# A change to a kernel

A Trainium2 kernel in raw Bass. Each change is traced through the code before it is run; then its result is given, and at the end why.

## The inputs

The reference program's inputs, by name, type and shape:

~~~text
x: float32 [32, 56, 512]
ctx_4096: float32 [32, 1500, 512]
L0_xattn_Wq: float32 [512, 512]
L0_xattn_bq: float32 [512]
L0_xattn_Wk: float32 [512, 512]
L0_xattn_bk: float32 [512]
L0_ffn_sign: float32 [512, 512]
L0_ffn_scale: float32 []
~~~

## The kernel

This version passes the check below. Parts that the changes do not touch are left out, as marked.

~~~python
from contextlib import ExitStack
import concourse.bass as bass
from concourse import mybir
F32 = mybir.dt.float32
F32R = mybir.dt.float32r
ALU = mybir.AluOpType
ACT = mybir.ActivationFunctionType
AX_X = mybir.AxisListType.X
HALF = 64
QUAD = 32
QUADS = 4
GROUPS = 3
AHEAD = 11
EARLY = 6
LOW = -1e30
def xattn_ffn_kernel(nc, x, ctx_in, Wq, bq, Wk, bk, sign, scale, out):
    B, T, D = x.shape
    S = ctx_in.shape[1]
    STEPS = B // 2
    C = D // 128
    J = D // QUAD
    KT_N = 12
    Q = S // KT_N
    KPG = KT_N // GROUPS
    GK = KPG * Q
    R = HALF + T
    SCALE = float(D) ** -0.5
    EPS = 1e-5
    MAIN = Q // 16 * 16
    REST = Q - (QUADS - 1) * QUAD
    GAPS = QUAD - REST
    assert Q * KT_N == S and 96 < Q < 128 and T <= HALF and STEPS % 2 == 0 and 6 <= AHEAD <= J
    x_v = x.rearrange("(n b) t d -> n b t d", b=2)
    out_v = out.rearrange("(n b) t d -> n b t d", b=2)
    ctx_rows = ctx_in.rearrange("b s d -> (b s) d")
    with ExitStack() as stack:
        def sb(name, shape):
            return stack.enter_context(nc.sbuf_tensor(name, shape, F32))
        def sb_r(name, shape):
            return stack.enter_context(nc.sbuf_tensor(name, shape, F32R))
        def pb(name, shape):
            return stack.enter_context(nc.psum_tensor(name, shape, F32))
        def sem(name):
            return stack.enter_context(nc.semaphore(name))
        keys = [sb(f"keys{i}", [128, 2, KT_N, D]) for i in range(2)]
        turned = sb("turned", [128, J, 2, KT_N, QUAD])
        wk = keys[1][:, 0, 0:C, :]
        wq = keys[1][:, 1, 0:C, :]
        wqk = sb("wqk", [128, C, D])
        qbias = sb("qbias", [128, C])
# ... lines 51 to 68 left out
        x_norm = sb("x_norm", [128, D])
        x_res = sb("x_res", [128, D])
        xn = sb("xn", [128, D])
        xn_turned = sb("xn_turned", [128, C, QUADS, QUAD])
        xnT = sb("xnT", [128, C, 2, T])
        crow = [sb(f"crow{i}", [128, 1]) for i in range(2)]
        qT = sb("qT", [128, QUADS, C, 2, T])
        gmax = sb("gmax", [128, QUADS])
        smax = sb("smax", [128, 1])
        cmax = sb("cmax", [128, 1])
        ebias = sb("ebias", [128, 1])
# ... lines 80 to 107 left out
        bank_b = pb("bank_b", [128, 512])
        bank_c = pb("bank_c", [128, 512])
# ... lines 110 to 115 left out
        x_norm_loaded = sem("x_norm_loaded")
# ... lines 117 to 138 left out
        turned_parts = sem("turned_parts")
        turned_ready = sem("turned_ready")
        turned_used = sem("turned_used")
        xstat_ready = sem("xstat_ready")
        xmv_ready = sem("xmv_ready")
        xvar_ready = sem("xvar_ready")
        xrstd_ready = sem("xrstd_ready")
        xn_ready = sem("xn_ready")
        xn_cleared = sem("xn_cleared")
        xn_turned_ready = sem("xn_turned_ready")
        x_spread = sem("x_spread")
        crow_ready = sem("crow_ready")
        xT_full = sem("xT_full")
        xT_copied = sem("xT_copied")
        q_full = sem("q_full")
        q_copied = sem("q_copied")
        first_q_full = sem("first_q_full")
        first_q_copied = sem("first_q_copied")
        first_q_spread_act = sem("first_q_spread_act")
        first_q_spread_dve = sem("first_q_spread_dve")
        q_spread_act = sem("q_spread_act")
        gmax_ready = sem("gmax_ready")
        smax_ready = sem("smax_ready")
        cmax_ready = sem("cmax_ready")
# ... lines 163 to 166 left out
        probsT_full = sem("probsT_full")
# ... lines 168 to 184 left out
        last_ffn_full = sem("last_ffn_full")
        last_ready = sem("last_ready")
        block = stack.enter_context(nc.Block())
        def over_steps(engine, step):
            step(0, 0, 0)
            step(1, 1, 0)
            with engine.Fori(0, STEPS // 2 - 3) as i:
                step(i * 2 + 2, 0, i + 1)
                step(i * 2 + 3, 1, i + 1)
            for p in range(STEPS - 4, STEPS):
                step(p, p % 2, p // 2)
        def is_first(p):
            return isinstance(p, int) and p == 0
        def is_second(p):
            return isinstance(p, int) and p == 1
        def is_last(p, back=0):
            return isinstance(p, int) and p >= STEPS - 1 - back
        @block.sync
        def _(sp):
            def load_keys(p, par, g, loaded=None):
                for b in range(2):
                    dst = keys[par][:, b, KPG * g:KPG * (g + 1), :].rearrange("q k d -> q (k d)")
                    at = p * (2 * S) + (b * S + g * GK)
                    if is_last(p) and b == 1 and g == GROUPS - 1:
                        src = ctx_rows[at:at + GK, :].rearrange("(q k) d -> q (k d)", k=KPG)
                        sp.dma_start(dst[0:MAIN], src[0:MAIN]).then_inc(keys_loaded[par], 16)
                        sp.dma_start(dst[MAIN:Q], src[MAIN:Q]).then_inc(keys_loaded[par], 16)
                    else:
                        src = ctx_rows[bass.ds(at, 128 * KPG), :].rearrange("(q k) d -> q (k d)", k=KPG)
                        sp.dma_start(dst, src).then_inc(loaded or keys_loaded[par], 16)
            def load_x(p, dst, loaded):
                src = x_v[bass.ds(p, 1)].rearrange("n b t d -> (n b) t d")
                for b in range(2):
                    sp.dma_start(dst[b * HALF:b * HALF + T, :], src[b]).then_inc(loaded, 16)
# ... lines 219 to 236 left out
            sp.wait_ge(acc_k_ready, C)
            sp.wait_ge(acc_q_ready, C)
            for g in range(GROUPS):
                load_keys(1, 1, g)
            def step(p, par, half):
                if not is_first(p):
                    sp.wait_ge(x1_ready, p)
                    load_x(p, x_res, x_res_loaded)
                if is_first(p):
                    sp.wait_ge(xn_ready, 2)
                    load_x(2, x_norm, x_norm_loaded)
                else:
                    sp.wait_ge(result_ready, p)
                    store(p - 1)
                if not (is_first(p) or is_last(p, 2)):
                    sp.wait_ge(xn_ready, p + 3)
                    load_x(p + 3, x_norm, x_norm_loaded)
                if not is_last(p, 1):
                    for g in range(GROUPS):
                        sp.wait_ge(attended_group, p * GROUPS + g + 1)
                        load_keys(p + 2, par, g)
                        if is_first(p) and g == 0:
                            sp.wait_ge(xn_ready, 3)
                            load_x(3, x_norm, x_norm_loaded)
            over_steps(sp, step)
            for h in range(2):
                cols = slice(h * D // 2, (h + 1) * D // 2)
                sp.wait_ge(last_ready, h + 1)
                for b in range(2):
                    sp.dma_start(out_v[STEPS - 1, b][:, cols],
# ... lines 267 to 269 left out
        def _(pool):
# ... lines 271 to 281 left out
            def x_rstd(p):
                pool.wait_ge(xmv_ready, p + 1)
                nc.gpsimd.tensor_tensor(xvar[0:R, :], xmv[0:R, 1:2], eps[0:R, :], ALU.add).then_inc(xvar_ready, 1)
                pool.wait_ge(xvar_ready, p + 1)
                nc.gpsimd.tensor_tensor(xrstd[0:R, :], xvar[0:R, :], minus_half[0:R, :],
                                        ALU.pow).then_inc(xrstd_ready, 1)
            def y_gain(p, par):
                pool.wait_ge(ymv_ready, p + 1)
                nc.gpsimd.tensor_tensor(yvar[0:R, :], ymv[0:R, 1:2], eps[0:R, :], ALU.add).then_inc(yvar_ready, 1)
                pool.wait_ge(yvar_ready, p + 1)
                nc.gpsimd.tensor_tensor(yrstd[0:R, :], yvar[0:R, :], minus_half[0:R, :],
                                        ALU.pow).then_inc(yrstd_ready, 1)
                if is_first(p):
                    pool.wait_ge(softplus_ready, 1)
                pool.wait_ge(yrstd_ready, p + 1)
                nc.gpsimd.tensor_tensor(ygain[par][0:R, :], yrstd[0:R, :], softplus[0:R, :],
                                        ALU.mult).then_inc(ygain_ready, 1)
            x_rstd(0)
            x_rstd(1)
            def step(p, par, half):
                if not is_first(p):
                    y_gain(p - 1, 1 - par)
                if not is_last(p, 1):
                    x_rstd(p + 2)
            over_steps(pool, step)
            y_gain(STEPS - 1, 1)
        @block.scalar
        def _(act):
            def copy(out_ap, in_ap):
                return nc.scalar.activation(out_ap, in_ap, ACT.Copy)
            def x_copy(p, bank):
                act.wait_ge(xT_full, p + 1)
                copy(xnT[:, :, :, :], bank[:, :].rearrange("p (c b h) -> p c b h", c=C, b=2)[
                    :, :, :, 0:T]).then_inc(xT_copied, 1)
            def x_to_quadrants(p):
                act.wait_ge(xn_turned_ready, p - 1)
                for i in range(QUADS):
                    b, t = i // 2, i % 2 * QUAD
                    n = min(QUAD, T - t)
                    for f in range(QUADS):
                        copy(xnT[QUAD * f:QUAD * (f + 1), :, b, t:t + n],
                             xn_turned[QUAD * i:QUAD * (i + 1), :, f, 0:n]).then_inc(x_spread, 1)
            def first_q_spread(yc):
                act.wait_ge(first_q_copied, yc + 1)
                for s in (1, 3):
                    for i in range(QUADS):
                        f = (i + s) % QUADS
                        copy(qT[QUAD * i:QUAD * (i + 1), s, yc, :, :],
                             qT[QUAD * f:QUAD * (f + 1), 0, yc, :, :]).then_inc(first_q_spread_act, 1)
            def q_spread_two(p):
                act.wait_ge(q_copied, p)
                for i in (0, 2):
                    f = (i + 2) % QUADS
                    copy(qT[QUAD * i:QUAD * (i + 2), 2, :, :, :],
                         qT[QUAD * f:QUAD * (f + 2), 0, :, :, :]).then_inc(q_spread_act, 1)
            def q_spread_odd(p):
                for s in (1, 3):
                    for i in range(QUADS):
                        f = (i + s) % QUADS
                        copy(qT[QUAD * i:QUAD * (i + 1), s, :, :, :],
                             qT[QUAD * f:QUAD * (f + 1), 0, :, :, :]).then_inc(q_spread_act, 1)
            def exps(p):
                act.wait_ge(ebias_ready, p + 1)
                for g in range(GROUPS):
                    nc.scalar.activation(
# ... lines 347 to 387 left out
            def step(p, par, half):
                if is_first(p):
                    x_copy(p + 1, bank_a)
                else:
                    y_to_quadrants(p - 1)
                    y_high(p - 1)
                exps(p)
                if not (is_first(p) or is_last(p)):
                    q_spread_two(p + 1)
                for g in range(GROUPS):
                    probs_copy(p, g)
                if is_first(p):
                    q_spread_two(p + 1)
                if not is_last(p):
                    q_spread_odd(p + 1)
                if not is_last(p, 1):
                    x_to_quadrants(p + 2)
            over_steps(act, step)
            for c in range(C):
                act.wait_ge(last_y_full, c + 1)
                copy(x1nT_high[:, c, :], scores[:, c, 0:R]).then_inc(last_high_ready, 1)
        @block.vector
        def _(dve):
            def turn(p, par, half, j):
                if not is_first(p):
                    dve.wait_ge(turned_used, (p - 1) * J + (j + 1))
                nc.vector.transpose(
                    turned[:, j, :, :, :].rearrange("p b k c -> p (b k) c"),
                    keys[par][:, :, :, QUAD * j:QUAD * (j + 1)].rearrange("p b k c -> p (b k) c")
                ).then_inc(turned_ready, 1)
            def turns(p, par, half, js):
                if js[0] == 0:
                    dve.wait_ge(keys_loaded[par], half * 96 + par * 96 + (16 if is_last(p) else 0))
                for j in js:
                    turn(p, par, half, j)
            def turn_thirds(g, n, j, done):
                ks = slice(KPG * g, KPG * (g + n))
                for b in range(2):
                    mm = nc.vector.transpose(turned[:, j, b, ks, :], keys[0][:, b, ks, QUAD * j:QUAD * (j + 1)])
                mm.then_inc(done, 1)
            def x_stats(p):
                dve.wait_ge(x_norm_loaded, p * 32 + 32)
                nc.vector.bn_stats(xstat[0:R, :], x_norm[0:R, :]).then_inc(xstat_ready, 1)
            def x_aggregate(p):
                nc.vector.bn_aggr(xmv[0:R, :], xstat[0:R, :]).then_inc(xmv_ready, 1)
            def x_normalise(p):
                dve.wait_ge(xrstd_ready, p + 1)
                if isinstance(p, int) and p <= 2:
                    dve.wait_ge(xT_full, p) if p else dve.wait_ge(xn_cleared, 1)
                else:
                    dve.wait_ge(xn_turned_ready, p - 2)
                nc.vector.tensor_scalar(xn[0:R, :], x_norm[0:R, :], xmv[0:R, 0:1], xrstd[0:R, :],
                                        ALU.subtract, ALU.mult).then_inc(xn_ready, 1)
            def x_turn(p):
                dve.wait_ge(xn_ready, p + 1)
                if not (isinstance(p, int) and p <= 2):
                    dve.wait_ge(x_spread, (p - 2) * (QUADS * QUADS))
                nc.vector.transpose(xn_turned[:, :, :, :].rearrange("p c f r -> p (c f) r"),
                                    xn[:, :].rearrange("p (c r) -> p c r", r=QUAD)).then_inc(xn_turned_ready, 1)
            FIRST_Q = (bank_c, attended, bank_a, bank_b)
            def first_q_add(yc):
                dve.wait_ge(first_q_full, yc + 1)
                if yc == 0:
                    dve.wait_ge(qbias_ready, 2)
                nc.vector.tensor_scalar(qT[:, 0, yc, :, :].rearrange("p b t -> p (b t)"), FIRST_Q[yc][:, 0:2 * T],
                                        qbias[:, yc:yc + 1], None, ALU.add).then_inc(first_q_copied, 1)
                dve.wait_ge(first_q_copied, yc + 1)
                for i in (0, 2):
                    f = (i + 2) % QUADS
                    nc.vector.tensor_copy(qT[QUAD * i:QUAD * (i + 2), 2, yc, :, :],
                                          qT[QUAD * f:QUAD * (f + 2), 0, yc, :, :]).then_inc(first_q_spread_dve, 1)
            def c_column(p, par, early=False):
                dve.wait_ge(xn_ready, p + 1)
                if not early:
                    dve.wait_ge(probsT_full, (p - 1) * GROUPS)
                nc.vector.tensor_tensor_reduce(out=cprod[0:R, :], in0=xn[0:R, :], in1=crep[0:R, :], scale=1.0,
                                               scalar=cconst[0:R, :], op0=ALU.mult, op1=ALU.add,
                                               accum_out=crow[par][0:R, :]).then_inc(crow_ready, 1)
            def q_add(p):
                dve.wait_ge(q_full, p)
                nc.vector.tensor_tensor(qT[:, 0, :, :, :].rearrange("p c b t -> p c (b t)"),
                                        bank_c[:, 0:C * 2 * T].rearrange("p (c n) -> p c n", c=C),
                                        qbias[:, :].rearrange("p (c o) -> p c o", o=1).to_broadcast([128, C, 2 * T]),
                                        ALU.add).then_inc(q_copied, 1)
            def softmax_bias(p, par):
                dve.wait_ge(turned_used, p * J + J)
                nc.vector.reduce_max(gmax[0:R, :], scores[0:R, :, 0:KT_N * QUAD], AX_X).then_inc(gmax_ready, 1)
                dve.wait_ge(gmax_ready, p + 1)
                nc.vector.reduce_max(smax[0:R, :], gmax[0:R, :], AX_X).then_inc(smax_ready, 1)
                dve.wait_ge(smax_ready, p + 1)
                dve.wait_ge(crow_ready, p + 1)
                nc.vector.tensor_tensor(cmax[0:R, :], smax[0:R, :], crow[par][0:R, :], ALU.add).then_inc(cmax_ready, 1)
                dve.wait_ge(cmax_ready, p + 1)
                nc.vector.tensor_tensor(ebias[0:R, :], crow[par][0:R, :], cmax[0:R, :],
                                        ALU.subtract).then_inc(ebias_ready, 1)
            def row_sums(p):
                dve.wait_ge(exp_ready, (p + 1) * GROUPS)
                nc.vector.reduce_sum(rsum[0:R, :], gsum[0:R, :], AX_X).then_inc(rsum_ready, 1)
                dve.wait_ge(rsum_ready, p + 1)
                nc.vector.reciprocal(rinv[0:R, :], rsum[0:R, :]).then_inc(rinv_ready, 1)
            def residual(p):
                dve.wait_ge(attended_group, p * GROUPS + GROUPS)
                dve.wait_ge(rinv_ready, p + 1)
                dve.wait_ge(x_res_loaded, p * 32 + 32)
                nc.vector.scalar_tensor_tensor(out=x1[0:R, :], in0=attended[0:R, :], scalar=rinv[0:R, :],
                                               in1=x_res[0:R, :], op0=ALU.mult, op1=ALU.add).then_inc(x1_ready, 1)
            def x1_stats(p):
                dve.wait_ge(x1_ready, p + 1)
                nc.vector.bn_stats(ystat[0:R, :], x1[0:R, :]).then_inc(ystat_ready, 1)
# ... lines 497 to 541 left out
            nc.vector.scalar_tensor_tensor(out=softplus[:], in0=gain, scalar=0.0, in1=glog[:],
                                           op0=ALU.max, op1=ALU.add).then_inc(softplus_ready, 1)
            dve.wait_ge(first_loaded[0], 32)
            for j in range(J):
                turn_thirds(0, 1, j, turned_parts)
            dve.wait_ge(qbias_full, 1)
            nc.vector.tensor_scalar(qbias[:], bank_b[:, 16:16 + C], SCALE, None, ALU.mult).then_inc(qbias_ready, 1)
            nc.vector.tensor_scalar(cconst[:], bank_b[:, 16 + C:17 + C], SCALE, None, ALU.mult).then_inc(qbias_ready, 1)
            dve.wait_ge(wqk_copied, C)
# ... lines 551 to 561 left out
                if j == 1:
                    for yc in range(EARLY // 2, C):
                        first_q_add(yc)
            for j in range(EARLY, J):
                turn_thirds(1, 2, j, turned_ready)
                if j == J - 4:
                    x_stats(1)
                    dve.wait_ge(xstat_ready, 2)
                if j == J - 3:
                    x_aggregate(1)
            dve.wait_ge(crep_ready, 1)
            c_column(0, 0, True)
            dve.wait_ge(crow_ready, 1)
            x_normalise(1)
            c_column(1, 1, True)
            def step(p, par, half):
                first, last = is_first(p), is_last(p)
                if not first:
                    residual(p - 1)
                    x1_stats(p - 1)
# ... lines 582 to 584 left out
                    x1_centre(p - 1)
                    x1_turn(p - 1)
                    turns(p, par, half, range(AHEAD + 1, J - 1))
                    if not is_last(p, 1):
                        x_stats(p + 2)
                        dve.wait_ge(xstat_ready, p + 3)
                    turns(p, par, half, (J - 1,))
                    if not is_last(p, 1):
                        x_aggregate(p + 2)
                    y_low(p - 1)
                softmax_bias(p, par)
                if not (first or is_last(p, 1)):
                    x_normalise(p + 2)
                    x_turn(p + 2)
                if first:
                    dve.wait_ge(signs_high_ready, C)
                    for c in range(C):
                        nc.vector.tensor_tensor(signs_low[:, c, :], signs[c][:, :], signs_high[:, c, :].bitcast(F32),
                                                ALU.subtract).then_inc(signs_split, 1)
                nxt = (p + 1, 1 - par, half + par)
                if not last:
                    q_add(p + 1)
                if not (first or last):
                    turns(*nxt, (0, 1))
                if not first:
# ... lines 610 to 612 left out
                    turns(*nxt, (0, 1, 2, 3))
                elif not last:
                    turns(*nxt, (2, 3))
                if first:
                    x_stats(2)
                    dve.wait_ge(xstat_ready, 3)
                if not last:
                    turns(*nxt, (4,))
                if first:
                    x_aggregate(2)
                if not last:
                    turns(*nxt, (5, 6))
                if first:
                    x_normalise(2)
                    x_turn(2)
                if not last:
                    turns(*nxt, (7,))
                if not is_last(p, 1):
                    c_column(p + 2, par)
                if not last:
                    turns(*nxt, range(8, AHEAD))
            over_steps(dve, step)
            p = STEPS - 1
            residual(p)
            x1_stats(p)
# ... lines 638 to 646 left out
            for h in range(2):
                cols = slice(h * D // 2, (h + 1) * D // 2)
                dve.wait_ge(last_ffn_full, h + 1)
                nc.vector.scalar_tensor_tensor(out=result[0:R, cols], in0=(bank_a, bank_c)[h][0:R, 0:D // 2],
                                               scalar=ygain[1][0:R, :], in1=x1[0:R, cols],
                                               op0=ALU.mult, op1=ALU.add).then_inc(last_ready, 1)
        @block.tensor
        def _(pe):
            def transpose_x(p, bank):
                pe.wait_ge(xn_ready, p + 1)
                for c in range(C):
                    mm = pe.transpose(bank[:, c * 128:c * 128 + R], xn[0:R, c * 128:(c + 1) * 128], ident[0:R, 0:R])
                mm.then_inc(xT_full, 1)
            def queries(p):
                if is_second(p):
                    pe.wait_ge(xT_copied, 2)
                else:
                    pe.wait_ge(x_spread, (p - 1) * (QUADS * QUADS))
                for yc in range(C):
                    for xc in range(C):
                        mm = pe.matmul(bank_c[:, yc * 2 * T:(yc + 1) * 2 * T], wqk[:, xc, yc * 128:(yc + 1) * 128],
                                       xnT[:, xc, :, :], start=(xc == 0), stop=(xc == C - 1))
                mm.then_inc(q_full, 1)
            def first_queries():
                pe.wait_ge(xT_copied, 1)
                for yc, bank in enumerate((bank_c, attended, bank_a, bank_b)):
                    if yc == C - 1:
                        pe.wait_ge(qbias_ready, 2)
                    for xc in range(C):
                        mm = pe.matmul(bank[:, 0:2 * T], wqk[:, xc, yc * 128:(yc + 1) * 128], xnT[:, xc, :, :],
                                       start=(xc == 0), stop=(xc == C - 1))
                    mm.then_inc(first_q_full, 1)
            def transpose_probs(p):
                for g in range(GROUPS):
                    bank = (bank_b[:, :], scores[:, 0, :], scores[:, 1, :])[g]
                    pe.wait_ge(exp_ready, p * GROUPS + (1 if g == 0 else GROUPS))
                    for k in range(KPG):
                        mm = pe.transpose(bank[0:Q, k * R:(k + 1) * R], probs[0:R, KPG * g + k, 0:Q], ident[0:R, 0:R])
                    mm.then_inc(probsT_full, 1)
            def attend(p, par):
# ... lines 687 to 690 left out
                for g in range(GROUPS):
# ... lines 692 to 694 left out
                    for k in range(KPG * g, KPG * (g + 1)):
                        for b in range(2):
                            mm = pe.matmul(attended[b * HALF:b * HALF + T, :], probsT[0:Q, k, b * HALF:b * HALF + T],
                                           keys[par][0:Q, b, k, :], start=(k == 0), stop=(k == KT_N - 1))
                    mm.then_inc(attended_group, 1)
            def score(p):
                if is_first(p):
                    pe.wait_ge(turned_parts, J + EARLY)
                else:
                    pe.wait_ge(q_spread_act, p * 10)
                if not is_first(p):
                    pe.wait_ge(exp_ready, p * GROUPS)
                for j in range(J):
# ... lines 708 to 711 left out
                    for i in range(QUADS):
                        n = REST if i == QUADS - 1 else QUAD
                        rows = slice(QUAD * i, QUAD * (i + 1))
                        columns = scores[:, i, 0:KT_N * QUAD].rearrange("p (k c) -> p k c", c=QUAD)
                        for b in range(2):
                            mm = pe.matmul(columns[b * HALF:b * HALF + T, :, 0:n],
                                           qT[rows, (j - i) % QUADS, j // QUADS, b, :],
                                           turned[rows, j, b, :, 0:n], start=(j == 0), stop=(j == J - 1))
                    mm.then_inc(turned_used, 1)
            def feed_forward(p):
                pe.wait_ge(y_high_ready, p + 1)
                if is_first(p):
                    pe.wait_ge(signs_split, C)
                for c in range(C):
                    pe.matmul(bank_a[0:R, :], x1nT_high[:, c, :], signs_high[:, c, :], start=(c == 0), stop=False)
                    pe.matmul(bank_a[0:R, :], x1nT_high[:, c, :], signs_low[:, c, :], start=False, stop=False)
                pe.wait_ge(y_low_ready, p + 1)
                for c in range(C):
                    mm = pe.matmul(bank_a[0:R, :], x1nT_low[:, c, :], signs_high[:, c, :], start=False,
                                   stop=(c == C - 1))
                mm.then_inc(ffn_full, 1)
# ... lines 733 to 760 left out
            def step(p, par, half):
                first, last = is_first(p), is_last(p)
                score(p)
                if first:
                    transpose_x(1, bank_a)
                if not last:
                    queries(p + 1)
                if not first:
                    feed_forward(p - 1)
                transpose_probs(p)
                attend(p, par)
            over_steps(pe, step)
            p = STEPS - 1
            keep_warm(bank_b, 9, ident)
            pe.wait_ge(x1n_ready, p + 1)
# ... lines 776 to 790 left out
_INS = ["x", "ctx_4096", "L0_xattn_Wq", "L0_xattn_bq", "L0_xattn_Wk", "L0_xattn_bk", "L0_ffn_sign", "L0_ffn_scale"]
def kernel(**inputs):
# ... lines 793 to 798 left out
    for name in _INS:
# ... lines 800 to 803 left out
        args.append(nc.dram_tensor(f"in_{name}", a.shape, _mybir.dt.from_np(a.dtype), kind="ExternalInput").ap())
    args.append(nc.dram_tensor("out_0", inputs["x"].shape, _mybir.dt.from_np(_np.dtype("float32")),
# ... lines 806 to 810 left out
~~~

## The check

Each version is built for the chip and then run in the instruction-level simulator with its race detector on. The run must end, and the outputs must be finite and agree with the reference within bounds. A version can fail by a data race, a semaphore race, a deadlock, NaN or inf, wrong values, a read of memory that it has not written, or a refusal by the build. The simulator fills memory that was never written with NaN and refuses most reads of bytes that still belong to an earlier tile.

## Change 1, to the kernel above

~~~diff
--- before.py
+++ after.py
@@ -10,6 +10,8 @@
 QUAD = 32
 QUADS = 4
 GROUPS = 3
+SLOTS = 12
+RING = 4
 AHEAD = 11
 EARLY = 6
 LOW = -1e30
@@ -29,7 +31,7 @@
     MAIN = Q // 16 * 16
     REST = Q - (QUADS - 1) * QUAD
     GAPS = QUAD - REST
-    assert Q * KT_N == S and 96 < Q < 128 and T <= HALF and STEPS % 2 == 0 and 6 <= AHEAD <= J
+    assert Q * KT_N == S and 96 < Q < 128 and T <= HALF and STEPS % 2 == 0 and 6 <= AHEAD <= SLOTS < J
     x_v = x.rearrange("(n b) t d -> n b t d", b=2)
     out_v = out.rearrange("(n b) t d -> n b t d", b=2)
     ctx_rows = ctx_in.rearrange("b s d -> (b s) d")
@@ -43,7 +45,7 @@
         def sem(name):
             return stack.enter_context(nc.semaphore(name))
         keys = [sb(f"keys{i}", [128, 2, KT_N, D]) for i in range(2)]
-        turned = sb("turned", [128, J, 2, KT_N, QUAD])
+        turned = sb("turned", [128, SLOTS, 2, KT_N, QUAD])
         wk = keys[1][:, 0, 0:C, :]
         wq = keys[1][:, 1, 0:C, :]
         wqk = sb("wqk", [128, C, D])
@@ -70,9 +72,10 @@
         x_res = sb("x_res", [128, D])
         xn = sb("xn", [128, D])
         xn_turned = sb("xn_turned", [128, C, QUADS, QUAD])
-        xnT = sb("xnT", [128, C, 2, T])
-        crow = [sb(f"crow{i}", [128, 1]) for i in range(2)]
-        qT = sb("qT", [128, QUADS, C, 2, T])
+        xnT = sb("xnT", [128, RING, C, 2, T])
+        queries_of = sb("queries_of", [128, RING, C, 2, T])
+        crow = [sb(f"crow{i}", [128, 1]) for i in range(RING)]
+        qT = sb("qT", [128, QUADS - 1, C, 2, T])
         gmax = sb("gmax", [128, QUADS])
         smax = sb("smax", [128, 1])
         cmax = sb("cmax", [128, 1])
@@ -185,20 +188,22 @@
         last_ffn_full = sem("last_ffn_full")
         last_ready = sem("last_ready")
         block = stack.enter_context(nc.Block())
-        def over_steps(engine, step):
-            step(0, 0, 0)
-            step(1, 1, 0)
-            with engine.Fori(0, STEPS // 2 - 3) as i:
-                step(i * 2 + 2, 0, i + 1)
-                step(i * 2 + 3, 1, i + 1)
-            for p in range(STEPS - 4, STEPS):
-                step(p, p % 2, p // 2)
+        def place(u):
+            return (u + 1) % RING
+        PE_X = (0, 1, 3, 5)
+        TURNED_X = [u for u in range(2, STEPS) if u not in PE_X]
+        def pe_x_count(u):
+            return PE_X.index(u) + 1
+        def turned_x_count(u):
+            return TURNED_X.index(u) + 1
+        def q_count(p):
+            return p + 1 if p < 2 else p + 2
         def is_first(p):
-            return isinstance(p, int) and p == 0
-        def is_second(p):
-            return isinstance(p, int) and p == 1
+            return p == 0
         def is_last(p, back=0):
-            return isinstance(p, int) and p >= STEPS - 1 - back
+            return p >= STEPS - 1 - back
+        def x_of(p):
+            return ([2], [3, 4], [5, 6])[p] if p < 3 else [p + 4] if p < STEPS - 4 else []
         @block.sync
         def _(sp):
             def load_keys(p, par, g, loaded=None):
@@ -238,27 +243,28 @@
             sp.wait_ge(acc_q_ready, C)
             for g in range(GROUPS):
                 load_keys(1, 1, g)
+            def next_x(u):
+                sp.wait_ge(xn_ready, u)
+                load_x(u, x_norm, x_norm_loaded)
             def step(p, par, half):
                 if not is_first(p):
                     sp.wait_ge(x1_ready, p)
                     load_x(p, x_res, x_res_loaded)
-                if is_first(p):
-                    sp.wait_ge(xn_ready, 2)
-                    load_x(2, x_norm, x_norm_loaded)
-                else:
+                if p < 3:
+                    next_x(2 * p + 2)
+                if not is_first(p):
                     sp.wait_ge(result_ready, p)
                     store(p - 1)
-                if not (is_first(p) or is_last(p, 2)):
-                    sp.wait_ge(xn_ready, p + 3)
-                    load_x(p + 3, x_norm, x_norm_loaded)
+                if 3 <= p < STEPS - 5:
+                    next_x(p + 5)
                 if not is_last(p, 1):
                     for g in range(GROUPS):
                         sp.wait_ge(attended_group, p * GROUPS + g + 1)
                         load_keys(p + 2, par, g)
-                        if is_first(p) and g == 0:
-                            sp.wait_ge(xn_ready, 3)
-                            load_x(3, x_norm, x_norm_loaded)
-            over_steps(sp, step)
+                        if p < 3 and g == (0 if is_first(p) else 1):
+                            next_x(2 * p + 3)
+            for p in range(STEPS):
+                step(p, p % 2, p // 2)
             for h in range(2):
                 cols = slice(h * D // 2, (h + 1) * D // 2)
                 sp.wait_ge(last_ready, h + 1)
@@ -301,45 +307,46 @@
             def step(p, par, half):
                 if not is_first(p):
                     y_gain(p - 1, 1 - par)
-                if not is_last(p, 1):
-                    x_rstd(p + 2)
-            over_steps(pool, step)
+                for u in x_of(p):
+                    x_rstd(u)
+            for p in range(STEPS):
+                step(p, p % 2, p // 2)
             y_gain(STEPS - 1, 1)
         @block.scalar
         def _(act):
             def copy(out_ap, in_ap):
                 return nc.scalar.activation(out_ap, in_ap, ACT.Copy)
-            def x_copy(p, bank):
-                act.wait_ge(xT_full, p + 1)
-                copy(xnT[:, :, :, :], bank[:, :].rearrange("p (c b h) -> p c b h", c=C, b=2)[
+            def x_copy(u, bank):
+                act.wait_ge(xT_full, pe_x_count(u))
+                copy(xnT[:, place(u), :, :, :], bank[:, :].rearrange("p (c b h) -> p c b h", c=C, b=2)[
                     :, :, :, 0:T]).then_inc(xT_copied, 1)
-            def x_to_quadrants(p):
-                act.wait_ge(xn_turned_ready, p - 1)
+            def x_to_quadrants(u):
+                act.wait_ge(xn_turned_ready, turned_x_count(u))
                 for i in range(QUADS):
                     b, t = i // 2, i % 2 * QUAD
                     n = min(QUAD, T - t)
                     for f in range(QUADS):
-                        copy(xnT[QUAD * f:QUAD * (f + 1), :, b, t:t + n],
+                        copy(xnT[QUAD * f:QUAD * (f + 1), place(u), :, b, t:t + n],
                              xn_turned[QUAD * i:QUAD * (i + 1), :, f, 0:n]).then_inc(x_spread, 1)
             def first_q_spread(yc):
                 act.wait_ge(first_q_copied, yc + 1)
                 for s in (1, 3):
                     for i in range(QUADS):
                         f = (i + s) % QUADS
-                        copy(qT[QUAD * i:QUAD * (i + 1), s, yc, :, :],
-                             qT[QUAD * f:QUAD * (f + 1), 0, yc, :, :]).then_inc(first_q_spread_act, 1)
-            def q_spread_two(p):
-                act.wait_ge(q_copied, p)
+                        copy(qT[QUAD * i:QUAD * (i + 1), s - 1, yc, :, :],
+                             queries_of[QUAD * f:QUAD * (f + 1), place(0), yc, :, :]).then_inc(first_q_spread_act, 1)
+            def q_spread_two(u):
+                act.wait_ge(q_copied, q_count(u - 1))
                 for i in (0, 2):
                     f = (i + 2) % QUADS
-                    copy(qT[QUAD * i:QUAD * (i + 2), 2, :, :, :],
-                         qT[QUAD * f:QUAD * (f + 2), 0, :, :, :]).then_inc(q_spread_act, 1)
-            def q_spread_odd(p):
+                    copy(qT[QUAD * i:QUAD * (i + 2), 1, :, :, :],
+                         queries_of[QUAD * f:QUAD * (f + 2), place(u), :, :, :]).then_inc(q_spread_act, 1)
+            def q_spread_odd(u):
                 for s in (1, 3):
                     for i in range(QUADS):
                         f = (i + s) % QUADS
-                        copy(qT[QUAD * i:QUAD * (i + 1), s, :, :, :],
-                             qT[QUAD * f:QUAD * (f + 1), 0, :, :, :]).then_inc(q_spread_act, 1)
+                        copy(qT[QUAD * i:QUAD * (i + 1), s - 1, :, :, :],
+                             queries_of[QUAD * f:QUAD * (f + 1), place(u), :, :, :]).then_inc(q_spread_act, 1)
             def exps(p):
                 act.wait_ge(ebias_ready, p + 1)
                 for g in range(GROUPS):
@@ -398,21 +405,26 @@
                     probs_copy(p, g)
                 if is_first(p):
                     q_spread_two(p + 1)
+                if p in (1, 2):
+                    x_copy(2 * p + 1, bank_c)
                 if not is_last(p):
                     q_spread_odd(p + 1)
-                if not is_last(p, 1):
-                    x_to_quadrants(p + 2)
-            over_steps(act, step)
+                if x_of(p):
+                    x_to_quadrants(x_of(p)[-1])
+            for p in range(STEPS):
+                step(p, p % 2, p // 2)
             for c in range(C):
                 act.wait_ge(last_y_full, c + 1)
                 copy(x1nT_high[:, c, :], scores[:, c, 0:R]).then_inc(last_high_ready, 1)
         @block.vector
         def _(dve):
             def turn(p, par, half, j):
-                if not is_first(p):
-                    dve.wait_ge(turned_used, (p - 1) * J + (j + 1))
+                if j >= SLOTS:
+                    dve.wait_ge(turned_used, p * J + j - SLOTS + 1)
+                elif not is_first(p):
+                    dve.wait_ge(turned_used, (p - 1) * J + (j + SLOTS if j < J - SLOTS else j) + 1)
                 nc.vector.transpose(
-                    turned[:, j, :, :, :].rearrange("p b k c -> p (b k) c"),
+                    turned[:, j % SLOTS, :, :, :].rearrange("p b k c -> p (b k) c"),
                     keys[par][:, :, :, QUAD * j:QUAD * (j + 1)].rearrange("p b k c -> p (b k) c")
                 ).then_inc(turned_ready, 1)
             def turns(p, par, half, js):
@@ -430,18 +442,20 @@
                 nc.vector.bn_stats(xstat[0:R, :], x_norm[0:R, :]).then_inc(xstat_ready, 1)
             def x_aggregate(p):
                 nc.vector.bn_aggr(xmv[0:R, :], xstat[0:R, :]).then_inc(xmv_ready, 1)
-            def x_normalise(p):
-                dve.wait_ge(xrstd_ready, p + 1)
-                if isinstance(p, int) and p <= 2:
-                    dve.wait_ge(xT_full, p) if p else dve.wait_ge(xn_cleared, 1)
+            def x_normalise(u):
+                dve.wait_ge(xrstd_ready, u + 1)
+                if is_first(u):
+                    dve.wait_ge(xn_cleared, 1)
+                elif u - 1 in PE_X:
+                    dve.wait_ge(xT_full, pe_x_count(u - 1))
                 else:
-                    dve.wait_ge(xn_turned_ready, p - 2)
+                    dve.wait_ge(xn_turned_ready, turned_x_count(u - 1))
                 nc.vector.tensor_scalar(xn[0:R, :], x_norm[0:R, :], xmv[0:R, 0:1], xrstd[0:R, :],
                                         ALU.subtract, ALU.mult).then_inc(xn_ready, 1)
-            def x_turn(p):
-                dve.wait_ge(xn_ready, p + 1)
-                if not (isinstance(p, int) and p <= 2):
-                    dve.wait_ge(x_spread, (p - 2) * (QUADS * QUADS))
+            def x_turn(u):
+                dve.wait_ge(xn_ready, u + 1)
+                if turned_x_count(u) > 1:
+                    dve.wait_ge(x_spread, (turned_x_count(u) - 1) * (QUADS * QUADS))
                 nc.vector.transpose(xn_turned[:, :, :, :].rearrange("p c f r -> p (c f) r"),
                                     xn[:, :].rearrange("p (c r) -> p c r", r=QUAD)).then_inc(xn_turned_ready, 1)
             FIRST_Q = (bank_c, attended, bank_a, bank_b)
@@ -449,26 +463,27 @@
                 dve.wait_ge(first_q_full, yc + 1)
                 if yc == 0:
                     dve.wait_ge(qbias_ready, 2)
-                nc.vector.tensor_scalar(qT[:, 0, yc, :, :].rearrange("p b t -> p (b t)"), FIRST_Q[yc][:, 0:2 * T],
+                nc.vector.tensor_scalar(queries_of[:, place(0), yc, :, :].rearrange("p b t -> p (b t)"), FIRST_Q[yc][:, 0:2 * T],
                                         qbias[:, yc:yc + 1], None, ALU.add).then_inc(first_q_copied, 1)
                 dve.wait_ge(first_q_copied, yc + 1)
                 for i in (0, 2):
                     f = (i + 2) % QUADS
-                    nc.vector.tensor_copy(qT[QUAD * i:QUAD * (i + 2), 2, yc, :, :],
-                                          qT[QUAD * f:QUAD * (f + 2), 0, yc, :, :]).then_inc(first_q_spread_dve, 1)
-            def c_column(p, par, early=False):
-                dve.wait_ge(xn_ready, p + 1)
-                if not early:
-                    dve.wait_ge(probsT_full, (p - 1) * GROUPS)
+                    nc.vector.tensor_copy(qT[QUAD * i:QUAD * (i + 2), 1, yc, :, :],
+                                          queries_of[QUAD * f:QUAD * (f + 2), place(0), yc, :, :]).then_inc(first_q_spread_dve, 1)
+            def c_column(u, p=None):
+                dve.wait_ge(xn_ready, u + 1)
+                if p is not None:
+                    dve.wait_ge(probsT_full, (p + 1) * GROUPS)
                 nc.vector.tensor_tensor_reduce(out=cprod[0:R, :], in0=xn[0:R, :], in1=crep[0:R, :], scale=1.0,
                                                scalar=cconst[0:R, :], op0=ALU.mult, op1=ALU.add,
-                                               accum_out=crow[par][0:R, :]).then_inc(crow_ready, 1)
-            def q_add(p):
-                dve.wait_ge(q_full, p)
-                nc.vector.tensor_tensor(qT[:, 0, :, :, :].rearrange("p c b t -> p c (b t)"),
-                                        bank_c[:, 0:C * 2 * T].rearrange("p (c n) -> p c n", c=C),
-                                        qbias[:, :].rearrange("p (c o) -> p c o", o=1).to_broadcast([128, C, 2 * T]),
-                                        ALU.add).then_inc(q_copied, 1)
+                                               accum_out=crow[u % RING][0:R, :]).then_inc(crow_ready, 1)
+            def q_add(full, bank, u, n, y0, y1):
+                dve.wait_ge(q_full, full)
+                nc.vector.tensor_tensor(
+                    queries_of[:, place(u):place(u) + n, y0:y1, :, :].rearrange("p n c b t -> p c n (b t)"),
+                    bank[:, 0:(y1 - y0) * n * 2 * T].rearrange("p (c n m) -> p c n m", n=n, m=2 * T),
+                    qbias[:, y0:y1].rearrange("p (c n o) -> p c n o", n=1, o=1).to_broadcast([128, y1 - y0, n, 2 * T]),
+                    ALU.add).then_inc(q_copied, 1)
             def softmax_bias(p, par):
                 dve.wait_ge(turned_used, p * J + J)
                 nc.vector.reduce_max(gmax[0:R, :], scores[0:R, :, 0:KT_N * QUAD], AX_X).then_inc(gmax_ready, 1)
@@ -476,9 +491,9 @@
                 nc.vector.reduce_max(smax[0:R, :], gmax[0:R, :], AX_X).then_inc(smax_ready, 1)
                 dve.wait_ge(smax_ready, p + 1)
                 dve.wait_ge(crow_ready, p + 1)
-                nc.vector.tensor_tensor(cmax[0:R, :], smax[0:R, :], crow[par][0:R, :], ALU.add).then_inc(cmax_ready, 1)
+                nc.vector.tensor_tensor(cmax[0:R, :], smax[0:R, :], crow[p % RING][0:R, :], ALU.add).then_inc(cmax_ready, 1)
                 dve.wait_ge(cmax_ready, p + 1)
-                nc.vector.tensor_tensor(ebias[0:R, :], crow[par][0:R, :], cmax[0:R, :],
+                nc.vector.tensor_tensor(ebias[0:R, :], crow[p % RING][0:R, :], cmax[0:R, :],
                                         ALU.subtract).then_inc(ebias_ready, 1)
             def row_sums(p):
                 dve.wait_ge(exp_ready, (p + 1) * GROUPS)
@@ -542,7 +557,7 @@
             nc.vector.scalar_tensor_tensor(out=softplus[:], in0=gain, scalar=0.0, in1=glog[:],
                                            op0=ALU.max, op1=ALU.add).then_inc(softplus_ready, 1)
             dve.wait_ge(first_loaded[0], 32)
-            for j in range(J):
+            for j in range(SLOTS):
                 turn_thirds(0, 1, j, turned_parts)
             dve.wait_ge(qbias_full, 1)
             nc.vector.tensor_scalar(qbias[:], bank_b[:, 16:16 + C], SCALE, None, ALU.mult).then_inc(qbias_ready, 1)
@@ -562,20 +577,21 @@
                 if j == 1:
                     for yc in range(EARLY // 2, C):
                         first_q_add(yc)
-            for j in range(EARLY, J):
+            for j in range(EARLY, SLOTS):
                 turn_thirds(1, 2, j, turned_ready)
-                if j == J - 4:
-                    x_stats(1)
-                    dve.wait_ge(xstat_ready, 2)
-                if j == J - 3:
-                    x_aggregate(1)
+            x_stats(1)
+            dve.wait_ge(xstat_ready, 2)
+            turn(0, 0, 0, SLOTS)
+            x_aggregate(1)
+            for j in range(SLOTS + 1, J):
+                turn(0, 0, 0, j)
             dve.wait_ge(crep_ready, 1)
-            c_column(0, 0, True)
+            c_column(0)
             dve.wait_ge(crow_ready, 1)
             x_normalise(1)
-            c_column(1, 1, True)
+            c_column(1)
             def step(p, par, half):
-                first, last = is_first(p), is_last(p)
+                first, last, ahead = is_first(p), is_last(p), x_of(p)
                 if not first:
                     residual(p - 1)
                     x1_stats(p - 1)
@@ -585,25 +601,33 @@
                     x1_centre(p - 1)
                     x1_turn(p - 1)
                     turns(p, par, half, range(AHEAD + 1, J - 1))
-                    if not is_last(p, 1):
-                        x_stats(p + 2)
-                        dve.wait_ge(xstat_ready, p + 3)
+                    if ahead:
+                        x_stats(ahead[0])
+                        dve.wait_ge(xstat_ready, ahead[0] + 1)
                     turns(p, par, half, (J - 1,))
-                    if not is_last(p, 1):
-                        x_aggregate(p + 2)
+                    if ahead:
+                        x_aggregate(ahead[0])
                     y_low(p - 1)
                 softmax_bias(p, par)
-                if not (first or is_last(p, 1)):
-                    x_normalise(p + 2)
-                    x_turn(p + 2)
+                if ahead and not first:
+                    x_normalise(ahead[0])
+                    if len(ahead) == 1:
+                        x_turn(ahead[0])
                 if first:
                     dve.wait_ge(signs_high_ready, C)
                     for c in range(C):
                         nc.vector.tensor_tensor(signs_low[:, c, :], signs[c][:, :], signs_high[:, c, :].bitcast(F32),
                                                 ALU.subtract).then_inc(signs_split, 1)
                 nxt = (p + 1, 1 - par, half + par)
-                if not last:
-                    q_add(p + 1)
+                if p < 2:
+                    q_add(q_count(p), bank_c, p + 1, 1, 0, C)
+                elif p == 2:
+                    q_add(q_count(p) - 1, bank_c, 3, 2, 0, C // 2)
+                    q_add(q_count(p), bank_b, 3, 2, C // 2, C)
+                elif not last:
+                    u = p + p % 2 + 1
+                    half_c = (1 - p % 2) * C // 2
+                    q_add(q_count(p), bank_c, u, min(2, STEPS - u), half_c, half_c + C // 2)
                 if not (first or last):
                     turns(*nxt, (0, 1))
                 if not first:
@@ -613,25 +637,29 @@
                     turns(*nxt, (0, 1, 2, 3))
                 elif not last:
                     turns(*nxt, (2, 3))
-                if first:
-                    x_stats(2)
-                    dve.wait_ge(xstat_ready, 3)
+                x_late = 2 if first else ahead[1] if len(ahead) > 1 else None
+                if x_late:
+                    x_stats(x_late)
+                    dve.wait_ge(xstat_ready, x_late + 1)
                 if not last:
                     turns(*nxt, (4,))
-                if first:
-                    x_aggregate(2)
+                if x_late:
+                    x_aggregate(x_late)
+                if len(ahead) > 1:
+                    c_column(ahead[0], p)
                 if not last:
                     turns(*nxt, (5, 6))
-                if first:
-                    x_normalise(2)
-                    x_turn(2)
+                if x_late:
+                    x_normalise(x_late)
+                    x_turn(x_late)
                 if not last:
                     turns(*nxt, (7,))
-                if not is_last(p, 1):
-                    c_column(p + 2, par)
+                if ahead:
+                    c_column(ahead[-1], p)
                 if not last:
                     turns(*nxt, range(8, AHEAD))
-            over_steps(dve, step)
+            for p in range(STEPS):
+                step(p, p % 2, p // 2)
             p = STEPS - 1
             residual(p)
             x1_stats(p)
@@ -652,20 +680,22 @@
                                                op0=ALU.mult, op1=ALU.add).then_inc(last_ready, 1)
         @block.tensor
         def _(pe):
-            def transpose_x(p, bank):
-                pe.wait_ge(xn_ready, p + 1)
+            def transpose_x(u, bank):
+                pe.wait_ge(xn_ready, u + 1)
                 for c in range(C):
                     mm = pe.transpose(bank[:, c * 128:c * 128 + R], xn[0:R, c * 128:(c + 1) * 128], ident[0:R, 0:R])
                 mm.then_inc(xT_full, 1)
-            def queries(p):
-                if is_second(p):
-                    pe.wait_ge(xT_copied, 2)
-                else:
-                    pe.wait_ge(x_spread, (p - 1) * (QUADS * QUADS))
-                for yc in range(C):
+            def queries(bank, u, n, y0, y1):
+                for v in range(u, u + n):
+                    if v in PE_X:
+                        pe.wait_ge(xT_copied, pe_x_count(v))
+                    else:
+                        pe.wait_ge(x_spread, turned_x_count(v) * (QUADS * QUADS))
+                for yc in range(y0, y1):
                     for xc in range(C):
-                        mm = pe.matmul(bank_c[:, yc * 2 * T:(yc + 1) * 2 * T], wqk[:, xc, yc * 128:(yc + 1) * 128],
-                                       xnT[:, xc, :, :], start=(xc == 0), stop=(xc == C - 1))
+                        mm = pe.matmul(bank[:, (yc - y0) * n * 2 * T:(yc - y0 + 1) * n * 2 * T],
+                                       wqk[:, xc, yc * 128:(yc + 1) * 128], xnT[:, place(u):place(u) + n, xc, :, :],
+                                       start=(xc == 0), stop=(xc == C - 1))
                 mm.then_inc(q_full, 1)
             def first_queries():
                 pe.wait_ge(xT_copied, 1)
@@ -673,8 +703,8 @@
                     if yc == C - 1:
                         pe.wait_ge(qbias_ready, 2)
                     for xc in range(C):
-                        mm = pe.matmul(bank[:, 0:2 * T], wqk[:, xc, yc * 128:(yc + 1) * 128], xnT[:, xc, :, :],
-                                       start=(xc == 0), stop=(xc == C - 1))
+                        mm = pe.matmul(bank[:, 0:2 * T], wqk[:, xc, yc * 128:(yc + 1) * 128],
+                                       xnT[:, place(0), xc, :, :], start=(xc == 0), stop=(xc == C - 1))
                     mm.then_inc(first_q_full, 1)
             def transpose_probs(p):
                 for g in range(GROUPS):
@@ -699,7 +729,7 @@
                     mm.then_inc(attended_group, 1)
             def score(p):
                 if is_first(p):
-                    pe.wait_ge(turned_parts, J + EARLY)
+                    pe.wait_ge(turned_parts, SLOTS + EARLY)
                 else:
                     pe.wait_ge(q_spread_act, p * 10)
                 if not is_first(p):
@@ -714,9 +744,12 @@
                         rows = slice(QUAD * i, QUAD * (i + 1))
                         columns = scores[:, i, 0:KT_N * QUAD].rearrange("p (k c) -> p k c", c=QUAD)
                         for b in range(2):
-                            mm = pe.matmul(columns[b * HALF:b * HALF + T, :, 0:n],
-                                           qT[rows, (j - i) % QUADS, j // QUADS, b, :],
-                                           turned[rows, j, b, :, 0:n], start=(j == 0), stop=(j == J - 1))
+                            if j % QUADS == i:
+                                q = queries_of[rows, place(p), j // QUADS, b, :]
+                            else:
+                                q = qT[rows, (j - i) % QUADS - 1, j // QUADS, b, :]
+                            mm = pe.matmul(columns[b * HALF:b * HALF + T, :, 0:n], q,
+                                           turned[rows, j % SLOTS, b, :, 0:n], start=(j == 0), stop=(j == J - 1))
                     mm.then_inc(turned_used, 1)
             def feed_forward(p):
                 pe.wait_ge(y_high_ready, p + 1)
@@ -763,13 +796,24 @@
                 score(p)
                 if first:
                     transpose_x(1, bank_a)
-                if not last:
-                    queries(p + 1)
+                if p < 2:
+                    queries(bank_c, p + 1, 1, 0, C)
+                elif p == 2:
+                    queries(bank_c, 3, 2, 0, C // 2)
+                    queries(bank_b, 3, 2, C // 2, C)
+                elif not last:
+                    u = p + p % 2 + 1
+                    half_c = (1 - p % 2) * C // 2
+                    queries(bank_c, u, min(2, STEPS - u), half_c, half_c + C // 2)
                 if not first:
                     feed_forward(p - 1)
+                if p in (1, 2):
+                    pe.wait_ge(q_copied, q_count(p))
+                    transpose_x(2 * p + 1, bank_c)
                 transpose_probs(p)
                 attend(p, par)
-            over_steps(pe, step)
+            for p in range(STEPS):
+                step(p, p % 2, p // 2)
             p = STEPS - 1
             keep_warm(bank_b, 9, ident)
             pe.wait_ge(x1n_ready, p + 1)
~~~

### Trace

1. Hunks in order.
 - Constants: SLOTS=12, RING=4, and a new assert.
 - SBUF: `turned` has 12 slots, `xnT` and new `queries_of` have 4 places, `crow` has 4 tiles, `qT` has 3 shifts.
 - Loops: `over_steps` is replaced by Python loops. `place`, `PE_X`, `TURNED_X`, `q_count` and `x_of` are new.
 - sync: `next_x` schedules `x_norm` loads.
 - gpsimd: `x_rstd` follows `x_of`.
 - scalar: places and counts for `xT_copied`, `x_spread`, `q_spread_act`, plus an `x_copy` from `bank_c` at p=1,2.
 - vector: ring waits in `turn`, changed `x_normalise`, `x_turn`, `c_column`, `q_add`, and a second x in steps 1 and 2.
 - tensor: paired queries in `bank_c`/`bank_b`, `transpose_x(3)` and `transpose_x(5)` in `bank_c`, score operands.

2. Space and shapes. Four first-query banks and `C - 1` imply C=4, J=16. `turned` loses 4·2·12·32·4 = 12288 bytes per partition. The x and query buffers gain 3+4-1 = 6 places of 32T bytes, at most 12288 for T=64. Two extra `crow` columns are tiny. A paired output is 2·2·2T = 8T columns, at most 512, so it stays in one bank. `q_add` has three free dimensions (c, n, m), which fits the 3-D patterns of tensor_tensor. One PSUM input is used.

3. Does a transpose overwrite a live `turned` slot? For j=12, p=0, slot 0 waits `turned_used` 1, the end of score(0) at j=0. For p=1, j=0 the wait is 13, covering old j=12 in slot 0; j=4 waits 5; j=12 waits 17. For a middle p=5, j=15 waits 84, which is score(5) at j=3. Step 0 gives `turned_parts` 12+6 = 18, and for j from EARLY on `turned_ready` gets 6+4 = 10, equal to the former J-EARLY. Score's exact `turned_ready` wait is left out. The ring closes on the printed counts.

4. Is an x or query place reused early? place(0..6) = 1,2,3,0,1,2,3. Steps 0 and 1 query 1 and 2, step 2 queries 3 and 4, steps 3 and 4 query halves of 5 and 6, steps 5 and 6 halves of 7 and 8. x7 is written to place 0 in ACT step 3, after `q_spread_two(4)` waited `q_copied` 5; queries(3,4) finished in step 2. x9 goes to place 2 in step 5, after both reads of x5. An odd u gives place 0 or 2, so the slice never wraps. At the last pair u=STEPS-1 and n=1. `queries_of` places 0 and 1 are rewritten in step 5, after score(4). These accesses are ordered.

5. Counts: `q_full` and `q_copied` reach 1, 2, then 3 and 4 in step 2, then 5. `q_count` gives 1,2,4,5. `TURNED_X` is 2,4,6,7,8, so the `x_spread` waits are 16,32,48,64. `PE_X` counts 0,1,3,5 as 1..4. ACT copies x3 in step 1 and x5 in step 2, matching `xT_full` 3 and 4.

6. Banks. `transpose_x(3, bank_c)` waits `q_copied` 2, after the previous `q_add`. The next `queries(bank_c,3,2,...)` waits `xT_copied` 3, so `x_copy` has read. In step 2 `bank_b` is written by queries, read by the second `q_add`, and reused by `transpose_probs(2)` after the `q_copied` 4 wait. The earlier probabilities copy is ordered by waits in attend, which are partly left out. No collision is visible.

7. Can the new waits cycle? In step 1 DVE normalises x3 before `q_add`; PE can then pass `q_copied` 2 and `xn_ready` 4. SP's `next_x(4)` waits `xn_ready` 4 before `result_ready` 1. `next_x(5)` waits `xn_ready` 5, produced by DVE while it turns keys for step 2, already loaded in SP step 0. `next_x(7)` in step 2 is fed the same way. Last load: p=STEPS-6 loads STEPS-1. No cycle appears.

8. `crow[u % RING]`: step 3 writes `crow[3]` after softmax_bias(3) read it. The `probsT_full` value (p+1)*3 equals the former value at that step.

9. Who orders the reuse of `xn` in step 1? DVE issues `x_aggregate(4)`, `c_column(3, 1)` reading `xn[0:R, :]`, turns 5 and 6, then `x_normalise(4)` writing `xn[0:R, :]`. `x_normalise(4)` waits `xrstd_ready` 5, whose chain goes back to `x_aggregate(4)`, issued before `c_column(3)`. It also waits `xT_full` 3, set by the PE transpose, which says nothing of the reduction. Turns 5 and 6 wait `turned_used` 22 and 23, both from score(1). None follows `crow_ready` 4.

10. Was this pair covered before? In the old body c_column(p+2) was the last `xn` reader of a step, and the next step's `x1_ready`, `gmax_ready` and `smax_ready` self-waits came before `x_normalise`. Between `c_column(0)` and `x_normalise(1)` the code has `dve.wait_ge(crow_ready, 1)`, whose only visible purpose is this write after read. The turn's read is likewise guarded by `xn_turned_ready`. Step 2 repeats the gap: `c_column(5, 2)`, turns 5 and 6, `x_normalise(6)`, with waits `xrstd_ready` 7 and `xT_full` 4.

11. Does queue order close it? The Trainium skill's VectorE page says the DRAIN is a start-to-start gap and not a data-visibility fence. It measures same-engine read-after-write; for write-after-read it states no hazard, and the strict FIFO queue makes real damage unlikely. Whether the detector accepts the pair by queue order is not settled by the printed code, but `x_stats`, `wait_ge(xstat_ready, ...)`, turn, `x_aggregate` shows that an intervening instruction was not relied upon.

12. Weighing: ring slots, places, counts, banks and liveness close. What remains is `xn` read by `c_column(ahead[0], p)` and rewritten by `x_normalise(x_late)` in steps 1 and 2, with no semaphore between. The forecast is a reported data race, with substantial doubt because both accesses sit in one in-order queue.

Verdict before the run: it fails with a data race (chance of passing: 45 in 100).

### Result

The version failed with a data race.

~~~text
RaceCondition: Single-core race (core 0)
WRITE(xn) without proper synchronization with prior op READ(xn) which is DVE instruction #159, but this WRITE is only synchronized with DVE instructions through #158.
Prior Instruction I-1696 : DVE TENSOR_TENSOR_REDUCE wait:S[probsT_full]>=6 out=[dt.float32@probs_set:[[1536, 120], [1, 512]], dt.float32@crow3_set:[[1, 120], [1, 1]]] in=[dt.float32@xn_set:[[512, 120], [1, 512]], dt.float32@crep_set:[[512, 120], [1, 512]], dt.float32@cconst_set:[[1, 120], [1, 1]], 1] isa_opcode=174 verify=True op_name=TENSOR_TENSOR_REDUCE rd1_en=True subdim=0 shape=CustomDveShape.TTSS imm2=0.0 row=1 perf_max=0 stateful=False 
Current Instruction I-1703 : DVE TensorScalarPtr wait:S[xT_full]>=3 out=[dt.float32@xn_set:[[512, 120], [1, 512]]] in=[dt.float32@x_norm_set:[[512, 120], [1, 512]], dt.float32@xmv_set:[[2, 120], [1, 1]], dt.float32@xrstd_set:[[1, 120], [1, 1]]] op0=AluOpType.subtract reverse0=False op1=AluOpType.mult reverse1=False apply_transpose=False is_tensor_scalar_addr=False is_scalar_tensor_tensor=False is_tensor_tensor_scan=False negate_second_output=False  update:S[xn_ready]++1
~~~

## Trying a fix

Step 9 found it: #159 is `c_column(3, 1)` reading `xn` with `probsT_full` 6; the WRITE with `xT_full` 3 is `x_normalise(4)`, synchronized only through #158. The write needs `crow_ready` 4, or 6 in step 2, hence a wait for `x_late` directly before it.

~~~diff
--- before.py
+++ after.py
@@ -651,4 +651,5 @@
                     turns(*nxt, (5, 6))
                 if x_late:
+                    dve.wait_ge(crow_ready, x_late)
                     x_normalise(x_late)
                     x_turn(x_late)
~~~

Before `x_normalise(2)`, `(4)` and `(6)`, `crow_ready` has had 2, 4 and 6 increments issued, so the waits order the reductions and cannot deadlock. The next `c_column` then also writes `cprod` after a finished one. Other steps have self-waits between the reader and the next write. The remaining risk is a fault the first hid, in the paired queries, the later ring places or a left-out line; the printed counts close, so passing is likely. Chance of passing: 87 in 100.

The patched version passed the check.

The pass confirms that `dve.wait_ge(crow_ready, x_late)` closes the reported pair, and no later fault appears; the patched version was not run on a chip. The wait cures the fault with a real order and keeps the change's plan. Both accesses sit in one in-order queue, so by inference a chip may not need this wait; what the pass shows is that the checker is satisfied. For `x_late` 6 it mends the gap in step 2, which no run tested alone; for 2, earlier self-waits already give the order.

## Why change 1 failed

The rule that decides, borne out by the message: for this race detector a DVE write needs a wait or an explicit drain that covers an earlier DVE read of the same bytes, directly or through a later DVE instruction; queue order does not count. Before the change, self-waits in `softmax_bias` stood between a step's `c_column` and the next normalise.

The Trainium skill's PSUM page says that the VectorE queue is strict FIFO. The stale data that its VectorE page measures come from a same-engine read-after-write, and this pair is a write after a read, so by inference only the checker objects.

The trace in hindsight. The forecast was right. Steps 9 and 10 decided it: they name the exact pair and the missing semaphore, and they hold. Step 11 left open whether queue order satisfies the detector; the message settles that it does not. Step 3 rested partly on the left-out `turned_ready` wait in `score`, and step 6 on left-out lines of `attend`; the run of the patched version shows no fault that the checker reports there. The second instance in step 10, `c_column(5, 2)` before `x_normalise(6)`, is the same gap; the failing run did not reach it, and the patched version closes it with `crow_ready` 6.

To carry over. When a change adds or moves a write of a shared buffer, list the last compute instruction on the same engine that reads that buffer and find a wait or an explicit drain that covers it or a later compute instruction of that engine; neither a wait on the other engine's reader, where that says nothing of this one, nor instructions between them satisfies this race detector.
